# A change to a kernel

A Trainium2 kernel in Tile for eight cores. Each change is traced through the code before it is run; then its result is given, and at the end why.

## The inputs

From the reference program:

~~~python
kernel_name = 'mk_cond_resid_d4_seqx_r2_4bebe5'
~~~

The reference program's inputs, by name, type and shape, before any split over the cores:

~~~text
x: bfloat16 [32, 128, 2048]
cond_128: bfloat16 [32, 128]
fside_S_0: bfloat16 [128]
L0_cond_W0: bfloat16 [128, 128]
L0_cond_b0: bfloat16 [128]
L0_cond_W1: bfloat16 [128, 128]
L0_cond_b1: bfloat16 [128]
L0_cond_W2: bfloat16 [128, 8]
L0_cond_b2: bfloat16 [8]
L0_cond_weight: bfloat16 [8, 128, 128, 1]
L0_cond_bias_k: bfloat16 [8, 128]
L1_cond_weight: bfloat16 [128, 32, 9]
L1_cond_c_weight: bfloat16 [128, 128]
L2_cond_W0: bfloat16 [128, 128]
L2_cond_b0: bfloat16 [128]
L2_cond_W1: bfloat16 [128, 128]
L2_cond_b1: bfloat16 [128]
L2_cond_W2: bfloat16 [128, 8]
L2_cond_b2: bfloat16 [8]
L2_cond_weight: bfloat16 [8, 128, 128, 1]
L2_cond_bias_k: bfloat16 [8, 128]
L3_cond_W0: bfloat16 [128, 128]
L3_cond_b0: bfloat16 [128]
L3_cond_W1: bfloat16 [128, 128]
L3_cond_b1: bfloat16 [128]
L3_cond_W2: bfloat16 [128, 8]
L3_cond_b2: bfloat16 [8]
L3_cond_weight: bfloat16 [8, 128, 128, 1]
L3_cond_bias_k: bfloat16 [8, 128]
~~~

## The kernel

This version passes the check below. Lines that stand in the diff are not repeated here, as marked.

~~~python
from concourse import mybir, bass
from concourse.libnrt import PhysicalAddress, get_dma_mask_from_physical, logical_to_physical_core_id
from concourse.masks import make_identity
BF = mybir.dt.bfloat16
F32 = mybir.dt.float32
# ... lines 6 to 18 stand in the diff
        "cond_128": (("core_a", "core_b", "hbm"), None),
    }
# ... lines 21 to 257 stand in the diff
                    for i, (b, h0, n) in enumerate(ROUNDS):
                        nc.sync.dma_start(out=out[b][:, h0 : h0 + n], in_=mine[b][:, h0 : h0 + n])
                        cc.wait_inc(cc.sems[i], ENGINES_TO_RANK0, acquire=[recv[i][:]])
                        nc.sync.dma_start(out=outv[b][:, 1:8, h0 : h0 + n], in_=recv[i][:])
                else:
                    dst = logical_to_physical_core_id(arm.logical - rank, arm.node_id_4 & 1, trn_type="TRN2")
                    mask = get_dma_mask_from_physical(arm.pa.phys, dst)
                    assert bin(mask).count("1") == (16 if rank < 4 else 8), (rank, mask)
                    for i, (b, h0, n) in enumerate(ROUNDS):
                        cc.remote_dma(
                            recv[i][:, rank - 1, :], mine[b][:, h0 : h0 + n], remote_sem=cc.sems[i],
                            pid=PhysicalAddress.from_phys(dst).pnc, routing_id=arm.pa.rid, dma_engine_mask=mask,
                        )
~~~

## The check

Each version is built for the chip and then run in the instruction-level simulator with its race detector on. The run must end, and the outputs must be finite and agree with the reference within bounds. A version can fail by a data race, a semaphore race, a deadlock, NaN or inf, wrong values, a read of memory that it has not written, or a refusal by the build. The simulator fills memory that was never written with NaN and refuses most reads of bytes that still belong to an earlier tile. Tile gives a tile its slot at its first write; tiles of one tag take their slots in the order in which the code first writes them, while other ready work may be reordered; a deadlock over slots is found when the kernel is built.

## Change 1, to the kernel above

~~~diff
--- before.py
+++ after.py
@@ -6,13 +6,16 @@
 ACT = mybir.ActivationFunctionType
 ALU = mybir.AluOpType
 AX = mybir.AxisListType
+ET = mybir.EngineType
 NB = 4
 H = 2048
+X0 = 1040
 CH = [(0, 256), (256, 512), (768, 512), (1280, 512), (1792, 256)]
 ROUNDS = [(0, 0, 256), (0, 256, 512), (0, 768, 512), (0, 1280, 512), (0, 1792, 256),
           (1, 0, 768), (1, 768, 512), (1, 1280, 768),
           (2, 0, 1280), (2, 1280, 768), (3, 0, 1280), (3, 1280, 768)]
 ENGINES_TO_RANK0 = 3 * 16 + 4 * 8
+NETS = {0: "L0", 2: "L2", 3: "L3"}
 def input_shard_spec():
     return {
         "x": (("core_a", "core_b", "hbm"), None, None),
@@ -21,237 +24,337 @@
 def kernel(tc, ins, outs):
     nc = tc.nc
     x, out = ins["x"], outs[0]
+    V, S, T, G = nc.vector, nc.scalar, nc.tensor, nc.gpsimd
     with (
         tc.sbuf_pool(name="sbuf", bufs=1) as P,
         tc.sbuf_pool(name="work", bufs=3) as W,
         tc.psum_pool(name="pz", bufs=2) as PZ,
         tc.psum_pool(name="py", bufs=2) as PY,
-        nc.allow_non_contiguous_dma(reason="a transposed 4 x 128 load"),
+        nc.allow_non_contiguous_dma(reason="a transposed 4 x 128 load and columns"),
+        tc.manual_schedule(engines={ET.PE, ET.Activation, ET.DVE, ET.Pool, ET.SP}),
     ):
         recv = [P.tile([128, 7, n], BF, name=f"recv{i}") for i, (_, _, n) in enumerate(ROUNDS)]
         mine = [P.tile([128, H], BF, name=f"mine{b}") for b in range(NB)]
+        onesK = P.tile([128, 512], BF, name="onesK")
+        V.memset(onesK[:], 1.0 / 128)
+        dummy = P.tile([128, 1], BF, name="dummy")
+        S.activation(dummy[:], onesK[:, 0:1], ACT.Gelu)
+        xt = P.tile([128, NB, H + 2], BF, name="xt")
+        V.memset(xt[:, :, 0:1], 0.0)
+        V.memset(xt[:, :, H + 1 : H + 2], 0.0)
+        Z = P.tile([128, NB, 2, H + 8], BF, name="Z")
+        V.memset(Z[:, :, :, 0:4], 0.0)
+        V.memset(Z[:, :, :, H + 3 : H + 8], 0.0)
+        wd = P.tile([128, 10, 2, 32], BF, name="wd")
+        V.memset(wd[:, 9, :, :], 0.0)
+        E2 = P.tile([128, NB, 136], BF, name="E2")
+        V.memset(E2[:], 0.0)
+        def load(eng, name, shape, src):
+            t = P.tile(shape, BF, name=name)
+            eng.dma_start(out=t[:], in_=src)
+            return t
+        col = lambda k: ins[k][:].unsqueeze(1)
+        wview = lambda n: ins[f"{n}_cond_weight"][:, :, :, :].rearrange("k (h l) i one -> (k h) (l i one)", l=8)
+        bkview = lambda n: ins[f"{n}_cond_bias_k"][:, :].unsqueeze(1).broadcast_to([8, 16, 128])
+        w0, w1, w2, b0, b1, b2, wt, bk = ({} for _ in range(8))
+        def lw0(e, g): w0[g] = load(e, f"w0_{g}", [128, 128], ins[f"{NETS[g]}_cond_W0"][:, :])
+        def lw1(e, g): w1[g] = load(e, f"w1_{g}", [128, 128], ins[f"{NETS[g]}_cond_W1"][:, :])
+        def lw2(e, g): w2[g] = load(e, f"w2_{g}", [128, 8], ins[f"{NETS[g]}_cond_W2"][:, :])
+        def lb0(e, g): b0[g] = load(e, f"b0_{g}", [128, 1], col(f"{NETS[g]}_cond_b0"))
+        def lb1(e, g): b1[g] = load(e, f"b1_{g}", [128, 1], col(f"{NETS[g]}_cond_b1"))
+        def lb2(e, g): b2[g] = load(e, f"b2_{g}", [128, 8], ins[f"{NETS[g]}_cond_b2"][:].unsqueeze(0).broadcast_to([128, 8]))
+        def lwt(e, g): wt[g] = load(e, f"wt_{g}", [128, 1024], wview(NETS[g]))
+        def lbk(e, g): bk[g] = load(e, f"bk_{g}", [128, 128], bkview(NETS[g]))
+        Y = nc.sync
+        condT = load(Y, "condT", [128, NB], ins["cond_128"][:, :].rearrange("b d -> d b"))
+        lw0(Y, 0)
+        lw1(Y, 0)
+        lw2(Y, 0)
+        lwt(Y, 0)
+        wn = load(Y, "wn", [128, 288], ins["L1_cond_weight"][:, :, :].rearrange("o i t -> o (i t)"))
+        Y.dma_start(out=xt[:, 0, 1 : 1 + X0], in_=x[0][:, 0:X0])
+        lbk(Y, 0)
+        lw0(Y, 2)
+        lw0(Y, 3)
+        lw1(Y, 2)
+        lw1(Y, 3)
+        lwt(Y, 2)
+        lwt(Y, 3)
+        cwn = load(Y, "cwn", [128, 128], ins["L1_cond_c_weight"][:, :])
+        lbk(Y, 2)
+        lbk(Y, 3)
+        Y.dma_start(out=xt[:, 0, 1 + X0 : 1 + H], in_=x[0][:, X0:H])
+        Y.dma_start(out=xt[:, 1, 1 : 1 + H], in_=x[1])
+        Y.dma_start(out=xt[:, 2:4, 1 : 1 + H], in_=x[2:4, :, :].rearrange("b c h -> c b h"))
+        lb0(G, 0)
+        lb1(G, 0)
+        lb2(G, 0)
+        ident = P.tile([128, 128], BF, name="ident")
+        make_identity(nc, ident[:])
+        lb0(G, 2)
+        lb0(G, 3)
+        lw2(G, 2)
+        lw2(G, 3)
+        lb1(G, 2)
+        lb1(G, 3)
+        lb2(G, 2)
+        lb2(G, 3)
+        fs = load(G, "fs", [128, 1], col("fside_S_0"))
+        w2r, b2r = {}, {}
+        def prep(g):
+            w2r[g] = P.tile([128, 128], BF, name=f"w2r{g}")
+            V.tensor_copy(out=w2r[g][:].rearrange("p (k h) -> p k h", h=16), in_=w2[g][:].unsqueeze(2).broadcast_to([128, 8, 16]))
+            b2r[g] = P.tile([128, 128], BF, name=f"b2r{g}")
+            V.tensor_copy(out=b2r[g][:].rearrange("p (k h) -> p k h", h=16), in_=b2[g][:].unsqueeze(2).broadcast_to([128, 8, 16]))
+        def mm_h(ps, ws, nets, rhs):
+            for a, g in enumerate(nets):
+                r = condT[:] if rhs is None else rhs[:, a * NB : a * NB + NB]
+                T.matmul(ps[:, a * NB : a * NB + NB], lhsT=ws[g][:], rhs=r, start=True, stop=True)
+        def gelu(dst, ps, bs, nets):
+            for a, g in enumerate(nets):
+                s = slice(a * NB, a * NB + NB)
+                S.activation(dst[:, s], ps[:, s], ACT.Gelu, bias=bs[g][:])
+        def mm_lg(lg, nets, h2):
+            for a, g in enumerate(nets):
+                s = slice(a * NB, a * NB + NB)
+                T.matmul(lg[:, s, 0:8], lhsT=onesK[:, 0:128], rhs=b2[g][:].unsqueeze(1).broadcast_to([128, NB, 8]), start=True, stop=False)
+                for b in range(NB):
+                    c = a * NB + b
+                    T.matmul(lg[:, c, 0:8], lhsT=h2[:, c : c + 1].broadcast_to([128, 128]), rhs=w2[g][:], start=False, stop=b == NB - 1)
+                T.matmul(lg[:, s, 8], lhsT=b2r[g][:], rhs=onesK[:, 0:NB], start=True, stop=False)
+                T.matmul(lg[:, s, 8], lhsT=w2r[g][:], rhs=h2[:, s], start=False, stop=True)
+        def softmax_e(lg, n, tag):
+            mx = P.tile([128, n], F32, name=f"mx{tag}")
+            V.reduce_max(out=mx[:], in_=lg, axis=AX.X)
+            sh = P.tile([128, n, 9], F32, name=f"sh{tag}")
+            V.tensor_tensor(out=sh[:], in0=lg, in1=mx[:].unsqueeze(2).broadcast_to([128, n, 9]), op=ALU.subtract)
+            th = P.tile([128, n, 9], F32, name=f"th{tag}")
+            S.activation(th[:], sh[:], ACT.Tanh, scale=0.5)
+            dn = P.tile([128, n, 9], F32, name=f"dn{tag}")
+            V.tensor_scalar(out=dn[:], in0=th[:], scalar1=-1.0, scalar2=1.0, op0=ALU.mult, op1=ALU.add)
+            ex = P.tile([128, n, 9], F32, name=f"ex{tag}")
+            V.scalar_tensor_tensor(out=ex[:], in0=th[:], scalar=1.0, in1=dn[:], op0=ALU.add, op1=ALU.divide)
+            return ex
+        def softmax_r(ex, n, tag):
+            rs = P.tile([128, n], F32, name=f"rs{tag}")
+            V.reduce_sum(out=rs[:], in_=ex[:, :, 0:8], axis=AX.X)
+            V.reciprocal(out=rs[:], in_=rs[:])
+            return rs
+        def spread(dst, att):
+            V.tensor_tensor(out=dst, in0=mask16[:].unsqueeze(1).broadcast_to([128, NB, 16]),
+                            in1=att.unsqueeze(2).broadcast_to([128, NB, 16]), op=ALU.mult)
+        sm = PZ.tile([128, 2, 512], F32, name="sm", tag="z")
+        for _ in range(5):
+            T.matmul(sm[:, 1, :], lhsT=onesK[:, 0:128], rhs=onesK[:], start=True, stop=True)
+        h1a = P.tile([128, NB], BF, name="h1a")
+        h2a = P.tile([128, NB], BF, name="h2a")
+        mm_h(sm[:, 0, 0:4], w0, [0], None)
+        gelu(h1a, sm[:, 0, 0:4], b0, [0])
+        mm_h(sm[:, 0, 4:8], w1, [0], h1a)
+        gelu(h2a, sm[:, 0, 4:8], b1, [0])
+        mask16 = P.tile([128, 16], BF, name="mask16")
+        mask64 = P.tile([128, 64], BF, name="mask64")
+        gm = P.tile([128, 2], F32, name="gm")
+        prep(0)
+        lga = sm[:, 0, 16:52].rearrange("p (b k) -> p b k", k=9)
+        mm_lg(lga, [0], h2a)
+        with nc.allow_low_precision(reason="sums of one 1 and zeros"):
+            V.tensor_reduce(out=mask16[:], in_=ident[:].rearrange("p (k j) -> p j k", j=16), axis=AX.X, op=ALU.add)
+        exa = softmax_e(lga, NB, "a")
+        L0 = P.tile([128, NB, 16], BF, name="L0")
+        spread(L0[:], exa[:, :, 8])
+        bkd = P.tile([128, 2, 2, 64], BF, name="bkd")
+        S.activation(bkd[:], bk[0][:].rearrange("p (q c) -> p q c", q=2).unsqueeze(2).broadcast_to([128, 2, 2, 64]), ACT.Copy)
+        rsa = softmax_r(exa, NB, "a")
+        ap0 = PY.tile([128, NB, 16, 8], F32, name="ap0", tag="y")
+        for l in range(8):
+            T.matmul(ap0[:, :, :, l], lhsT=wt[0][:, 128 * l : 128 * l + 128], rhs=L0[:], start=True, stop=True)
+        cp0 = sm[:, 0, 64:72].rearrange("p (q b) -> p q b", q=2)
+        for q in range(2):
+            T.matmul(cp0[:, q, :], lhsT=bkd[:, q, :, :].rearrange("p s c -> p (s c)"), rhs=L0[:, :, 0], start=True, stop=True)
+        BT = P.tile([128, NB, 128], BF, name="BT")
+        c0 = P.tile([128, 2, NB], F32, name="c0")
+        def make_bt(b):
+            V.scalar_tensor_tensor(out=BT[:, b, :], in0=ap0[:, b, :, :].rearrange("p h l -> p (h l)"), scalar=rsa[:, b : b + 1],
+                                   in1=ident[:], op0=ALU.mult, op1=ALU.add)
+        make_bt(0)
+        V.tensor_tensor(out=c0[:], in0=cp0, in1=rsa[:].unsqueeze(1).broadcast_to([128, 2, NB]), op=ALU.mult)
+        with nc.allow_low_precision(reason="sums of one 1 and zeros"):
+            V.tensor_reduce(out=mask64[:], in_=ident[:].rearrange("p (k j) -> p j k", j=64), axis=AX.X, op=ALU.add)
+        V.tensor_reduce(out=gm[:], in_=ident[:].rearrange("p (a g j) -> p g a j", g=2, j=32), axis=AX.XY, op=ALU.add)
+        wn3 = wn[:].rearrange("o (i t) -> o t i", t=9)
+        V.tensor_scalar(out=wd[:, 0:9, 0, :], in0=wn3, scalar1=gm[:, 0:1], scalar2=None, op0=ALU.mult)
+        S.activation(wd[:, 0:9, 1, :], wn3, ACT.Copy, scale=gm[:, 1:2])
+        w4 = wd[:, 4, :, :].rearrange("o g i -> o (g i)")
+        V.tensor_add(out=w4, in0=w4, in1=mask64[:])
+        STEPS = [(b, j) for b in range(NB) for j in range(len(CH))]
+        zps, yps, y1s, ops = {}, {}, {}, {}
+        def span(i):
+            b, j = STEPS[i]
+            h0, n = CH[j]
+            lo = 3 if j == 0 else h0 + 8
+            hi = H + 4 if j == len(CH) - 1 else h0 + n + 8
+            return b, j, h0, n, lo, hi
+        def s1(i):
+            if i >= len(STEPS):
+                return
+            b, j, h0, n, lo, hi = span(i)
+            zp = zps[i] = PZ.tile([128, 2, 512], F32, name="zp", tag="z")
+            for q in range(2):
+                for s in range(2):
+                    T.matmul(zp[64 * s : 64 * s + 64, q, 0 : hi - lo], lhsT=BT[:, b, 64 * q : 64 * q + 64],
+                             rhs=xt[:, b, lo - 3 + s : hi - 3 + s], start=True, stop=True)
+        def addb(eng, dst, src, bias):
+            if eng is S:
+                S.activation(dst, src, ACT.Identity, bias=bias)
+            else:
+                V.tensor_scalar(out=dst, in0=src, scalar1=bias, scalar2=None, op0=ALU.add)
+        def zev(i, engs):
+            if i >= len(STEPS):
+                return
+            b, j, h0, n, lo, hi = span(i)
+            zp = zps[i]
+            m = hi - lo
+            a = 1 if j == 0 else 0
+            e = 1 if j == len(CH) - 1 else 0
+            for q in range(2):
+                addb(engs[q], Z[:, b, q, lo + a : hi - e], zp[:, q, a : m - e], c0[:, q, b : b + 1])
+            for q in range(2):
+                if a:
+                    addb(engs[1], Z[64:128, b, q, lo : lo + 1], zp[64:128, q, 0:1], c0[64:128, q, b : b + 1])
+                if e:
+                    addb(engs[1], Z[0:64, b, q, hi - 1 : hi], zp[0:64, q, m - 1 : m], c0[0:64, q, b : b + 1])
+        def conv(i):
+            b, j, h0, n, lo, hi = span(i)
+            yp = yps[i] = PY.tile([128, 512], F32, name="yp", tag="y")
+            for p in range(5):
+                for q in range(2):
+                    T.matmul(yp[64 * q : 64 * q + 64, 0:n], lhsT=cw[:, p, 64 * q : 64 * q + 64],
+                             rhs=Z[:, b, q, h0 + 2 * p : h0 + 2 * p + n], start=(p == 0), stop=(p == 4))
+        def halves(engs, n):
+            return [(engs[0], 0, n)] if len(engs) == 1 else [(engs[0], 0, n // 2), (engs[1], n // 2, n)]
+        def y1ev(i, engs):
+            b, j, h0, n, lo, hi = span(i)
+            y1 = y1s[i] = W.tile([128, 512], BF, name="y1")
+            for e, u, v in halves(engs, n):
+                addb(e, y1[:, u:v], yps[i][:, u:v], cb[:, b : b + 1])
+        def s3(i):
+            if i < 0:
+                return
+            b, j, h0, n, lo, hi = span(i)
+            op = ops[i] = PY.tile([128, 512], F32, name="op", tag="o")
+            for q in range(2):
+                T.matmul(op[64 * q : 64 * q + 64, 0:n], lhsT=MT[:, b, 64 * q : 64 * q + 64], rhs=y1s[i][:, 0:n], start=True, stop=True)
+        def oev(i, engs):
+            if i < 0:
+                return
+            b, j, h0, n, lo, hi = span(i)
+            for e, u, v in halves(engs, n):
+                addb(e, mine[b][:, h0 + u : h0 + v], ops[i][:, u:v], d[:, b : b + 1])
+        s1(0)
+        zev(0, (S, V))
+        tp = PY.tile([128, 6, 128], BF, name="tp", tag="y")
+        for p in range(5):
+            T.transpose(tp[:, p, :], wd[:, 2 * p : 2 * p + 2, :, :].rearrange("o s g i -> o (s g i)"), ident[:])
+        cw = P.tile([128, 6, 128], BF, name="cw")
+        V.tensor_copy(out=cw[:, 0:2, :], in_=tp[:, 0:2, :])
+        S.activation(cw[:, 2:5, :], tp[:, 2:5, :], ACT.Copy)
+        h1b = P.tile([128, 2 * NB], BF, name="h1b")
+        h2b = P.tile([128, 2 * NB], BF, name="h2b")
+        mm_h(sm[:, 1, 0:8], w0, [2, 3], None)
+        gelu(h1b, sm[:, 1, 0:8], b0, [2, 3])
+        conv(0)
+        mm_h(sm[:, 1, 8:16], w1, [2, 3], h1b)
+        gelu(h2b, sm[:, 1, 8:16], b1, [2, 3])
+        prep(2)
+        prep(3)
+        T.transpose(tp[:, 5, :], cwn[:], ident[:])
+        V.tensor_copy(out=cw[:, 5, :], in_=tp[:, 5, :])
+        lgb = sm[:, 1, 16:88].rearrange("p (b k) -> p b k", k=9)
+        mm_lg(lgb, [2, 3], h2b)
+        exb = softmax_e(lgb, 2 * NB, "b")
+        spread(E2[:, :, 7:135].rearrange("p b (j e) -> p b j e", e=8)[:, :, :, 0], exb[:, 0:NB, 8])
+        L3 = P.tile([128, NB, 16], BF, name="L3")
+        spread(L3[:], exb[:, NB : 2 * NB, 8])
+        rsb = softmax_r(exb, 2 * NB, "b")
+        cbp = sm[:, 0, 80:84]
+        T.matmul(cbp, lhsT=cw[:, 5, :], rhs=condT[:], start=True, stop=True)
+        cb = P.tile([128, NB], F32, name="cb")
+        V.tensor_scalar(out=cb[:], in0=cbp, scalar1=fs[:], scalar2=None, op0=ALU.add) if False else V.tensor_tensor(
+            out=cb[:], in0=cbp, in1=fs[:].broadcast_to([128, NB]), op=ALU.add)
+        y1ev(0, (S, V))
+        A2 = P.tile([128, NB, 128], BF, name="A2")
+        A3T = P.tile([128, NB, 128], BF, name="A3T")
+        MT = P.tile([128, NB, 128], BF, name="MT")
+        q1 = PY.tile([128, 512], F32, name="q1", tag="o")
+        q2 = PY.tile([128, NB, 16, 8], F32, name="q2", tag="o")
+        def agg2(dst, b):
+            for l in range(8):
+                T.matmul(dst, lhsT=E2[:, b, 7 - l : 135 - l], rhs=wt[2][:, 128 * l : 128 * l + 128], start=(l == 0), stop=(l == 7))
+        def ev_a(dst, src, r):
+            V.scalar_tensor_tensor(out=dst, in0=src, scalar=rsb[:, r : r + 1], in1=ident[:], op0=ALU.mult, op1=ALU.add)
+        agg2(q1[:, 0:128], 0)
+        ev_a(A2[:, 0, :], q1[:, 0:128], 0)
+        for l in range(8):
+            T.matmul(q2[:, :, :, l], lhsT=wt[3][:, 128 * l : 128 * l + 128], rhs=L3[:], start=True, stop=True)
+        a3v = lambda b: q2[:, b, :, :].rearrange("p h l -> p (h l)")
+        ev_a(A3T[:, 0, :], a3v(0), NB)
+        T.matmul(q1[:, 128:256], lhsT=A2[:, 0, :], rhs=A3T[:, 0, :], start=True, stop=True)
+        S.activation(MT[:, 0, :], q1[:, 128:256], ACT.Copy)
+        T.matmul(q1[:, 256:260], lhsT=bk[2][:], rhs=E2[:, :, 7], start=True, stop=True)
+        a2 = P.tile([128, NB], BF, name="a2")
+        V.tensor_tensor(out=a2[:], in0=q1[:, 256:260], in1=rsb[:, 0:NB], op=ALU.mult)
+        T.matmul(q1[:, 260:264], lhsT=bk[3][:], rhs=L3[:, :, 0], start=True, stop=True)
+        a3 = P.tile([128, NB], F32, name="a3")
+        V.tensor_tensor(out=a3[:], in0=q1[:, 260:264], in1=rsb[:, NB : 2 * NB], op=ALU.mult)
+        d = P.tile([128, NB], F32, name="d")
+        def make_d(b):
+            T.matmul(q1[:, 264 + b : 265 + b], lhsT=A3T[:, b, :], rhs=a2[:, b : b + 1], start=True, stop=True)
+            V.tensor_tensor(out=d[:, b : b + 1], in0=q1[:, 264 + b : 265 + b], in1=a3[:, b : b + 1], op=ALU.add)
+        make_d(0)
+        s3(0) if False else None
+        s1(1)
+        zev(1, (S, V))
+        for b in range(1, NB):
+            ev_a(A3T[:, b, :], a3v(b), NB + b)
+        for b in range(1, NB):
+            make_d(b)
+        s3(0)
+        oev(0, (S, V))
+        for b in range(1, NB):
+            make_bt(b)
+        s1(2)
+        zev(2, (S, S))
+        conv(1)
+        y1ev(1, (V,))
+        s3(1)
+        oev(1, (V,))
+        for i in range(2, len(STEPS)):
+            conv(i)
+            y1ev(i, (V,))
+            if i == 2:
+                q3 = PY.tile([128, NB, 128], F32, name="q3", tag="o")
+                for b in range(1, NB):
+                    agg2(q3[:, b, :], b)
+                for b in range(1, NB):
+                    ev_a(A2[:, b, :], q3[:, b, :], b)
+            if i == 3:
+                q4 = PY.tile([128, NB, 128], F32, name="q4", tag="o")
+                for b in range(1, NB):
+                    T.matmul(q4[:, b, :], lhsT=A2[:, b, :], rhs=A3T[:, b, :], start=True, stop=True)
+                S.activation(MT[:, 1:NB, :], q4[:, 1:NB, :], ACT.Copy)
+            if i > 2:
+                s3(i - 1)
+                oev(i - 1, (V,))
+            s1(i + 1)
+            zev(i + 1, (S, S))
+        s3(len(STEPS) - 1)
+        oev(len(STEPS) - 1, (S, V))
+        outv = out[:, :, :].rearrange("(r b) p n -> b p r n", b=NB)
         with tc.collective(
             replica_groups=[list(range(8))], shared_outs=[t[:] for t in recv], sems=len(ROUNDS)
         ) as cc:
-            def load(eng, name, shape, src, dtype=BF):
-                t = P.tile(shape, dtype, name=name)
-                eng.dma_start(out=t[:], in_=src)
-                return t
-            row = lambda k: ins[k][:].unsqueeze(0)
-            wview = lambda k: ins[k][:, :, :, :].rearrange("k (h l) i one -> (k h) (l i one)", l=8)
-            bkview = lambda k: ins[k][:, :].unsqueeze(1).broadcast_to([8, 16, 128])
-            w0, w1, w2, b0, b1, b2, wt, bk = ({} for _ in range(8))
-            condT = load(nc.scalar, "condT", [128, NB], ins["cond_128"][:, :].rearrange("b d -> d b"))
-            w0[0] = load(nc.sync, "w0_0", [128, 128], ins["L0_cond_W0"][:, :])
-            b0[0] = load(nc.scalar, "b0_0", [1, 128], row("L0_cond_b0"))
-            w1[0] = load(nc.sync, "w1_0", [128, 128], ins["L0_cond_W1"][:, :])
-            b1[0] = load(nc.scalar, "b1_0", [1, 128], row("L0_cond_b1"))
-            wt[0] = load(nc.sync, "wt_0", [128, 1024], wview("L0_cond_weight"))
-            w2[0] = load(nc.gpsimd, "w2_0", [128, 8], ins["L0_cond_W2"][:, :])
-            b2[0] = load(nc.gpsimd, "b2_0", [1, 8], row("L0_cond_b2"))
-            wn = load(nc.sync, "wn", [128, 288], ins["L1_cond_weight"][:, :, :].rearrange("o i t -> o (i t)"))
-            xt = [P.tile([128, H + 2], BF, name=f"x{b}") for b in range(NB)]
-            nc.sync.dma_start(out=xt[0][:, 1:1025], in_=x[0][:, 0:1024])
-            nc.sync.dma_start(out=xt[0][:, 1025:2049], in_=x[0][:, 1024:2048])
-            bk[0] = load(nc.gpsimd, "bk_0", [128, 128], bkview("L0_cond_bias_k"))
-            cwn = load(nc.gpsimd, "cwn", [128, 128], ins["L1_cond_c_weight"][:, :])
-            fs = load(nc.gpsimd, "fs", [1, 128], row("fside_S_0"))
-            for g, n in ((2, "L2"), (3, "L3")):
-                w0[g] = load(nc.sync, f"w0_{g}", [128, 128], ins[f"{n}_cond_W0"][:, :])
-                b0[g] = load(nc.gpsimd, f"b0_{g}", [1, 128], row(f"{n}_cond_b0"))
-                w1[g] = load(nc.sync, f"w1_{g}", [128, 128], ins[f"{n}_cond_W1"][:, :])
-                b1[g] = load(nc.gpsimd, f"b1_{g}", [1, 128], row(f"{n}_cond_b1"))
-                w2[g] = load(nc.gpsimd, f"w2_{g}", [128, 8], ins[f"{n}_cond_W2"][:, :])
-                b2[g] = load(nc.gpsimd, f"b2_{g}", [1, 8], row(f"{n}_cond_b2"))
-                wt[g] = load(nc.sync, f"wt_{g}", [128, 1024], wview(f"{n}_cond_weight"))
-                bk[g] = load(nc.gpsimd, f"bk_{g}", [128, 128], bkview(f"{n}_cond_bias_k"))
-            for b in range(1, NB):
-                nc.sync.dma_start(out=xt[b][:, 1 : H + 1], in_=x[b])
-            ones = P.tile([1, 128], BF, name="ones")
-            nc.vector.memset(ones[:], 1.0)
-            ident = P.tile([128, 128], BF, name="ident")
-            make_identity(nc, ident[:])
-            mask16 = P.tile([128, 16], BF, name="mask16")
-            mask64 = P.tile([128, 64], BF, name="mask64")
-            with nc.allow_low_precision(reason="sums of one 1 and zeros"):
-                nc.vector.tensor_reduce(out=mask16[:], in_=ident[:].rearrange("p (k j) -> p j k", j=16), axis=AX.X, op=ALU.add)
-                nc.vector.tensor_reduce(out=mask64[:], in_=ident[:].rearrange("p (k j) -> p j k", j=64), axis=AX.X, op=ALU.add)
-            Z = [P.tile([128, 2, H + 8], BF, name=f"z{b}") for b in range(NB)]
-            for b in range(NB):
-                nc.gpsimd.memset(xt[b][:, 0:1], 0.0)
-                nc.gpsimd.memset(xt[b][:, H + 1 : H + 2], 0.0)
-                nc.gpsimd.memset(Z[b][:, :, 0:4], 0.0)
-                nc.gpsimd.memset(Z[b][:, :, H + 3 : H + 8], 0.0)
-            E2 = P.tile([128, NB, 136], BF, name="E2")
-            nc.gpsimd.memset(E2[:], 0.0)
-            wd = P.tile([128, 5, 2, 2, 32], BF, name="wd")
-            nc.gpsimd.memset(wd[:], 0.0)
-            wn3 = wn[:].rearrange("o (i t) -> o t i", t=9)
-            for g in range(4):
-                r = slice(32 * g, 32 * g + 32)
-                nc.gpsimd.tensor_copy(
-                    out=wd[r, 0:4, :, g % 2, :], in_=wn3[r, 0:8, :].rearrange("o (p s) i -> o p s i", s=2))
-                nc.gpsimd.tensor_copy(out=wd[r, 4, 0, g % 2, :], in_=wn3[r, 8, :])
-            nc.gpsimd.tensor_add(
-                out=wd[:, 2, 0, :, :].rearrange("o g i -> o (g i)"),
-                in0=wd[:, 2, 0, :, :].rearrange("o g i -> o (g i)"), in1=mask64[:])
-            w2r, b2r = {}, {}
-            for g in (0, 2, 3):
-                w2r[g] = P.tile([128, 128], BF, name=f"w2r{g}")
-                nc.gpsimd.tensor_copy(out=w2r[g][:].rearrange("p (k h) -> p k h", h=16),
-                                      in_=w2[g][:].unsqueeze(2).broadcast_to([128, 8, 16]))
-                b2r[g] = P.tile([1, 128], BF, name=f"b2r{g}")
-                nc.gpsimd.tensor_copy(out=b2r[g][:].rearrange("p (k h) -> p k h", h=16),
-                                      in_=b2[g][:].unsqueeze(2).broadcast_to([1, 8, 16]))
-            bkd = P.tile([128, 2, 2, 64], BF, name="bkd")
-            nc.gpsimd.tensor_copy(out=bkd[:], in_=bk[0][:].rearrange("p (q c) -> p q c", q=2).unsqueeze(2).broadcast_to([128, 2, 2, 64]))
-            def routing(nets, tag):
-                G = len(nets)
-                hp = PZ.tile([128, G * NB], F32, name=f"hp{tag}", tag="z")
-                for a, g in enumerate(nets):
-                    s = slice(a * NB, a * NB + NB)
-                    nc.tensor.matmul(hp[:, s], lhsT=w0[g][:], rhs=condT[:], start=True, stop=False)
-                    nc.tensor.matmul(hp[:, s], lhsT=b0[g][:], rhs=ones[:, 0:NB], start=False, stop=True)
-                h1 = P.tile([128, G * NB], BF, name=f"h1{tag}")
-                nc.scalar.activation(h1[:], hp[:], ACT.Gelu)
-                hq = PZ.tile([128, G * NB], F32, name=f"hq{tag}", tag="z")
-                for a, g in enumerate(nets):
-                    s = slice(a * NB, a * NB + NB)
-                    nc.tensor.matmul(hq[:, s], lhsT=w1[g][:], rhs=h1[:, s], start=True, stop=False)
-                    nc.tensor.matmul(hq[:, s], lhsT=b1[g][:], rhs=ones[:, 0:NB], start=False, stop=True)
-                h2 = P.tile([128, G * NB], BF, name=f"h2{tag}")
-                nc.scalar.activation(h2[:], hq[:], ACT.Gelu)
-                lg = PZ.tile([128, G * NB, 9], F32, name=f"lg{tag}", tag="z")
-                for a, g in enumerate(nets):
-                    s = slice(a * NB, a * NB + NB)
-                    for b in range(NB):
-                        c = a * NB + b
-                        nc.tensor.matmul(lg[:, c, 0:8], lhsT=ones[:], rhs=b2[g][:], start=True, stop=False)
-                        nc.tensor.matmul(lg[:, c, 0:8], lhsT=h2[:, c : c + 1].broadcast_to([128, 128]), rhs=w2[g][:],
-                                         start=False, stop=True)
-                    nc.tensor.matmul(lg[:, s, 8], lhsT=b2r[g][:], rhs=ones[:, 0:NB], start=True, stop=False)
-                    nc.tensor.matmul(lg[:, s, 8], lhsT=w2r[g][:], rhs=h2[:, s], start=False, stop=True)
-                mx = P.tile([128, G * NB], F32, name=f"mx{tag}")
-                nc.vector.reduce_max(out=mx[:], in_=lg[:], axis=AX.X)
-                sh = P.tile([128, G * NB, 9], F32, name=f"sh{tag}")
-                nc.vector.tensor_tensor(out=sh[:], in0=lg[:], in1=mx[:].unsqueeze(2).broadcast_to([128, G * NB, 9]), op=ALU.subtract)
-                th = P.tile([128, G * NB, 9], F32, name=f"th{tag}")
-                nc.scalar.activation(th[:], sh[:], ACT.Tanh, scale=0.5)
-                dn = P.tile([128, G * NB, 9], F32, name=f"dn{tag}")
-                nc.vector.tensor_scalar(out=dn[:], in0=th[:], scalar1=-1.0, scalar2=1.0, op0=ALU.mult, op1=ALU.add)
-                nc.vector.reciprocal(out=dn[:], in_=dn[:])
-                ex = P.tile([128, G * NB, 9], F32, name=f"ex{tag}")
-                nc.vector.scalar_tensor_tensor(out=ex[:], in0=th[:], scalar=1.0, in1=dn[:], op0=ALU.add, op1=ALU.mult)
-                rs = P.tile([128, G * NB], F32, name=f"rs{tag}")
-                nc.vector.reduce_sum(out=rs[:], in_=ex[:, :, 0:8], axis=AX.X)
-                nc.vector.reciprocal(out=rs[:], in_=rs[:])
-                return ex, rs
-            def spread(dst, att):
-                nc.vector.tensor_tensor(
-                    out=dst, in0=mask16[:].unsqueeze(1).broadcast_to([128, NB, 16]),
-                    in1=att.unsqueeze(2).broadcast_to([128, NB, 16]), op=ALU.mult)
-            ex0, rs0 = routing([0], "a")
-            L0 = P.tile([128, NB, 16], BF, name="L0")
-            spread(L0[:], ex0[:, :, 8])
-            ap0 = PY.tile([128, NB, 16, 8], F32, name="ap0", tag="y")
-            for l in range(8):
-                nc.tensor.matmul(ap0[:, :, :, l], lhsT=wt[0][:, 128 * l : 128 * l + 128], rhs=L0[:], start=True, stop=True)
-            cp0 = PY.tile([128, 2, NB], F32, name="cp0", tag="o")
-            for q in range(2):
-                nc.tensor.matmul(cp0[:, q, :], lhsT=bkd[:, q, :, :].rearrange("p s c -> p (s c)"),
-                                 rhs=L0[:, :, 0], start=True, stop=True)
-            BT = [P.tile([128, 128], BF, name=f"BT{b}") for b in range(NB)]
-            c0 = P.tile([128, 2, NB], F32, name="c0")
-            def make_bt(b):
-                nc.vector.scalar_tensor_tensor(
-                    out=BT[b][:], in0=ap0[:, b, :, :].rearrange("p h l -> p (h l)"), scalar=rs0[:, b : b + 1], in1=ident[:],
-                    op0=ALU.mult, op1=ALU.add)
-            make_bt(0)
-            nc.vector.tensor_tensor(out=c0[:], in0=cp0[:], in1=rs0[:].unsqueeze(1).broadcast_to([128, 2, NB]), op=ALU.mult)
-            for b in range(1, NB):
-                make_bt(b)
-            tp = PZ.tile([128, 6, 128], BF, name="tp", tag="z")
-            for p in range(5):
-                nc.tensor.transpose(tp[:, p, :], wd[:, p, :, :, :].rearrange("o s g i -> o (s g i)"), ident[:])
-            nc.tensor.transpose(tp[:, 5, :], cwn[:], ident[:])
-            cw = P.tile([128, 6, 128], BF, name="cw")
-            nc.vector.tensor_copy(out=cw[:], in_=tp[:])
-            cbp = PY.tile([128, NB], F32, name="cbp", tag="o")
-            nc.tensor.matmul(cbp[:], lhsT=cw[:, 5, :], rhs=condT[:], start=True, stop=False)
-            nc.tensor.matmul(cbp[:], lhsT=fs[:], rhs=ones[:, 0:NB], start=False, stop=True)
-            cb = P.tile([128, NB], F32, name="cb")
-            nc.vector.tensor_copy(out=cb[:], in_=cbp[:])
-            ex2, rs2 = routing([2, 3], "b")
-            at = P.tile([128, 2, NB], F32, name="at")
-            nc.vector.tensor_tensor(out=at[:].rearrange("p a b -> p (a b)"), in0=ex2[:, :, 8], in1=rs2[:], op=ALU.mult)
-            spread(E2[:, :, 7:135].rearrange("p b (j e) -> p b j e", e=8)[:, :, :, 0], at[:, 0, :])
-            L3 = P.tile([128, NB, 16], BF, name="L3")
-            spread(L3[:], at[:, 1, :])
-            ap2 = PY.tile([128, NB, 128], F32, name="ap2", tag="y")
-            ap3 = PY.tile([128, NB, 16, 8], F32, name="ap3", tag="o")
-            for b in range(NB):
-                for l in range(8):
-                    nc.tensor.matmul(ap2[:, b, :], lhsT=E2[:, b, 7 - l : 135 - l], rhs=wt[2][:, 128 * l : 128 * l + 128],
-                                     start=(l == 0), stop=(l == 7))
-            for l in range(8):
-                nc.tensor.matmul(ap3[:, :, :, l], lhsT=wt[3][:, 128 * l : 128 * l + 128], rhs=L3[:], start=True, stop=True)
-            identb = ident[:].unsqueeze(1).broadcast_to([128, NB, 128])
-            A2 = P.tile([128, NB, 128], BF, name="A2")
-            nc.vector.tensor_tensor(out=A2[:], in0=ap2[:], in1=identb, op=ALU.add)
-            A3T = P.tile([128, NB, 128], BF, name="A3T")
-            nc.vector.tensor_tensor(out=A3T[:], in0=ap3[:].rearrange("p b h l -> p b (h l)"), in1=identb, op=ALU.add)
-            mp = PY.tile([128, NB, 128], F32, name="mp", tag="y")
-            for b in range(NB):
-                nc.tensor.matmul(mp[:, b, :], lhsT=A2[:, b, :], rhs=A3T[:, b, :], start=True, stop=True)
-            MT = P.tile([128, NB, 128], BF, name="MT")
-            nc.vector.tensor_copy(out=MT[:], in_=mp[:])
-            a2p = PY.tile([128, NB], F32, name="a2p", tag="o")
-            nc.tensor.matmul(a2p[:], lhsT=bk[2][:], rhs=E2[:, :, 7], start=True, stop=True)
-            a2 = P.tile([128, NB], BF, name="a2")
-            nc.vector.tensor_copy(out=a2[:], in_=a2p[:])
-            dp = PY.tile([128, NB], F32, name="dp", tag="o")
-            nc.tensor.matmul(dp[:], lhsT=bk[3][:], rhs=L3[:, :, 0], start=True, stop=False)
-            for b in range(NB):
-                nc.tensor.matmul(dp[:, b : b + 1], lhsT=A3T[:, b, :], rhs=a2[:, b : b + 1], start=False, stop=(b == NB - 1))
-            d = P.tile([128, NB], F32, name="d")
-            nc.vector.tensor_copy(out=d[:], in_=dp[:])
-            for b in range(NB):
-                for j, (h0, n) in enumerate(CH):
-                    lo = 3 if j == 0 else h0 + 8
-                    hi = H + 4 if j == len(CH) - 1 else h0 + n + 8
-                    m = hi - lo
-                    zp = PZ.tile([128, 2, 512], F32, name="zp", tag="z")
-                    for q in range(2):
-                        for s in range(2):
-                            nc.tensor.matmul(zp[64 * s : 64 * s + 64, q, 0:m], lhsT=BT[b][:, 64 * q : 64 * q + 64],
-                                             rhs=xt[b][:, lo - 3 + s : hi - 3 + s], start=True, stop=True)
-                    for q in range(2):
-                        bias = c0[:, q, b : b + 1]
-                        if j == 0:
-                            nc.scalar.activation(Z[b][0:64, q, lo + 1 : hi], zp[0:64, q, 1:m], ACT.Identity, bias=bias[0:64])
-                            nc.vector.tensor_scalar(out=Z[b][64:128, q, lo:hi], in0=zp[64:128, q, 0:m], scalar1=bias[64:128],
-                                                    scalar2=None, op0=ALU.add)
-                        elif j == len(CH) - 1:
-                            nc.scalar.activation(Z[b][0:64, q, lo:hi], zp[0:64, q, 0:m], ACT.Identity, bias=bias[0:64])
-                            nc.vector.tensor_scalar(out=Z[b][64:128, q, lo : hi - 1], in0=zp[64:128, q, 0 : m - 1], scalar1=bias[64:128],
-                                                    scalar2=None, op0=ALU.add)
-                        else:
-                            nc.scalar.activation(Z[b][:, q, lo:hi], zp[:, q, 0:m], ACT.Identity, bias=bias)
-                    yp = PY.tile([128, 512], F32, name="yp", tag="y")
-                    for p in range(5):
-                        for q in range(2):
-                            nc.tensor.matmul(yp[64 * q : 64 * q + 64, 0:n], lhsT=cw[:, p, 64 * q : 64 * q + 64],
-                                             rhs=Z[b][:, q, h0 + 2 * p : h0 + 2 * p + n], start=(p == 0), stop=(p == 4))
-                    y1 = W.tile([128, 512], BF, name="y1")
-                    nc.vector.tensor_scalar(out=y1[:, 0:n], in0=yp[:, 0:n], scalar1=cb[:, b : b + 1], scalar2=None, op0=ALU.add)
-                    op = PY.tile([128, 512], F32, name="op", tag="o")
-                    for q in range(2):
-                        nc.tensor.matmul(op[64 * q : 64 * q + 64, 0:n], lhsT=MT[:, b, 64 * q : 64 * q + 64], rhs=y1[:, 0:n],
-                                         start=True, stop=True)
-                    nc.vector.tensor_scalar(out=mine[b][:, h0 : h0 + n], in0=op[:, 0:n], scalar1=d[:, b : b + 1], scalar2=None,
-                                            op0=ALU.add)
-            outv = out[:, :, :].rearrange("(r b) p n -> b p r n", b=NB)
-            for arm in tc.SwitchCoreId([mybir.EngineType.Pool, mybir.EngineType.SP], n=512):
+            for arm in tc.SwitchCoreId([ET.Pool, ET.SP], n=512):
                 rank = arm.logical % 8
                 if rank == 0:
                     cc.wait_entry_barrier(synchronizes=[recv[0][:]])
~~~

### Trace

1. Hunks in order.
- Header: adds `ET`, `X0 = 1040` and `NETS`; `CH` and `ROUNDS` are unchanged.
- Pools: `PZ` and `PY` keep `bufs=2`. `tc.manual_schedule(engines={ET.PE, ET.Activation, ET.DVE, ET.Pool, ET.SP})` is added, so all five engines keep the order of the code.
- Setup: `xt` and `Z` become single tiles. `onesK`, `dummy` and a new layout of `wd` appear. Biases are loaded as columns or broadcast rows, and loads move to SP and Pool.
- Routing: split into `prep`, `mm_h`, `gelu`, `mm_lg`, `softmax_e` and `softmax_r`, over one PSUM tile `sm` (tag z, two banks).
- Aggregates: `ap0` (tag y) stays, `cp0` moves into `sm`, `tp` moves from tag z to tag y. `make_bt(0)` runs early and `make_bt(1..3)` late.
- Main loop: becomes `s1`, `zev`, `conv`, `y1ev`, `s3`, `oev` over 20 steps. `q1`, `q2`, `q3`, `q4` and `op` share tag o.
- Collective: now wraps only the sends and rank 0's waits and stores, after all compute.

2. PSUM space. Tag z holds `[128, 2, 512]` F32, 4096 B or two banks, times 2 slots, so 4 banks. Tag y holds at most 2048 B (`ap0` is 4·16·8·4 = 2048; `tp` is 6·128·2 = 1536, padded to a bank), 2 slots, 2 banks. Tag o is likewise 2 banks. The sum is 8, and the Trainium skill's PSUM page gives 8 banks per partition. It fits exactly.

3. SBUF space. The big tiles keep their sizes: `recv` 7·8192·2 = 114688 B, `mine` 16384, `xt` 16400, `Z` 32896. The new tiles are small. Growth is a few KiB at most, from a sum near 200000 B against about 212992 usable.

4. Halo writes of `Z`. Step 0: lo=3, hi=264, m=261, a=1. The main write covers columns 4..263 on both halves, and a second one covers column 3 on partitions 64:128. Partitions 0:64 keep the zero of `Z[:, :, :, 0:4]` there. A middle step, j=1: lo=264, hi=776, m=512. The last, j=4: lo=1800, hi=2052, m=252; the main write stops at 2050 and column 2051 is added on partitions 0:64, while the upper half keeps its memset zero from H+3 = 2051. Every column that `conv` reads is written.

5. Logit accumulation. `mm_lg` opens with `start=True` over columns 0:8 of four samples, with `onesK` at 1/128 over 128 equal rows of `b2`, which gives b2 itself. Four matmuls with `start=False` then add. The column-8 group's `start=True` clears bits only after the first group is complete, and cleared bits do not alter data. Sums are right.

6. Tag z in issue order: `sm`, `zp` 0, `zp` 1, and so on. Is `sm` finished before `s1(1)` needs a slot? Its last users are the `cbp` matmul and the `cb` add, both ahead of `s1(1)` in the code, and neither depends on `zp` 1. `zp` 0 is last read in `zev(0, (S, V))`, also ahead of `s1(1)` in the code. No cycle on this tag.

7. Tag o: `q1`, `q2`, then `op` 0 in `s3(0)`. `q1` is last used in `make_d(3)`, `q2` in `ev_a(A3T[:, 3, :], ...)`; both precede `s3(0)`. `op` 1 takes the other slot. `q3` at i=2 follows `oev(0)`. `q4` at i=3 follows `oev(1)`, and `op` 2 follows the reads of `q3`. This order can be carried out.

8. Tag y in order of first write: `ap0` (slot 0), `tp` (slot 1), `yp` 0 in `conv(0)`. The third tile needs one of the first two to be done. Which one is done by `conv(0)`?
- `ap0` is read by `make_bt(0)` early, but also by `for b in range(1, NB): make_bt(b)`, which stands after `oev(0, (S, V))`.
- `tp` gets five transposes before `conv(0)`, but its sixth, `T.transpose(tp[:, 5, :], cwn[:], ident[:])`, and the read `V.tensor_copy(out=cw[:, 5, :], in_=tp[:, 5, :])` stand after `conv(0)`.
So three tiles are live over two slots.

9. Can `tp` be released while `conv(0)` waits? On PE, the first matmul of `conv(0)` writes `yp` and needs the slot. The sixth transpose follows it on the same engine, and PE is in the manual schedule, so it cannot come forward. `tp`'s release needs that transpose and the DVE copy after it. PE would wait for itself.

10. Can `ap0` be released instead? `make_bt(1)` is a DVE instruction. In DVE order `y1ev(0, (S, V))` precedes it, and its V half reads `yps[0][:, 256//2:256]`, which `conv(0)` writes. DVE holds `y1ev(0)` until `conv(0)` is done, so `make_bt(1..3)` cannot run first. `conv(0)` waits for `make_bt(3)`, which waits for `y1ev(0)`, which waits for `conv(0)`. This way is closed too.

11. Does another line lend a slot? `PY` has `bufs=2`, and tag o has its own slots, so an idle `q1` slot does not help. A tile gets its slot at its first write and holds it until its last accessor, so reading only part of `ap0` early does not free it. The earlier code had `tp` under tag z and all four `make_bt` calls before any `yp`; the move of both, with `tp`'s sixth transpose and its copy after `conv(0)`, created the third live tile.

12. Remaining places. `wd[:, 9, :, :]` is zeroed before the fifth transpose reads slots 8 and 9. `cb`, `MT` and `d` are assigned before the functions using them are called. `tp` in bf16 has a transpose output of even runs. `scalar_tensor_tensor` reads at most one PSUM operand (`ap0`, `q1`, `q2` or `q3` beside SBUF `ident`). GpSimd touches only SBUF and DMA. No refusal is seen.

13. Weighing. The only fault found is the slot cycle on tag y at `conv(0)`. It depends on no timing: the kept order of PE and DVE makes it certain, and it is met while the kernel is built, before any value exists. Forecast: the build will report a deadlock over the `y` slots. The remaining doubt is whether `manual_schedule` holds the engine order as strictly as its name and engine list say.

Verdict before the run: it deadlocks (chance of passing: 5 in 100).

### Result

The version deadlocked.

~~~text
concourse.bass_interp.DeadlockException: Deadlock detected!
Tile yp_291 (needed by I-292, InstMatmult from kernel.py::232) is waiting for a slot of tag 'y' of pool 'py' (bufs=2); all of that tag's slots are held by ap0_247, tp_276.
If the tiles on a line above must be live at the same time, raise bufs= for their tag or give some of them another tag.
Core 0, ins I-293, InstMatmult from kernel.py::232 deadlocked waiting for instruction I-292, InstMatmult from kernel.py::232 to start in instruction I-293
Core 0, ins I-294, InstMatmult from kernel.py::232 deadlocked waiting for instruction I-292, InstMatmult from kernel.py::232 to start in instruction I-294
Core 0, ins I-298, InstMatmult from kernel.py::232 deadlocked waiting for instruction I-297, InstMatmult from kernels/tile_own_f
~~~

## Trying a fix

Steps 8 to 10 found it: the message's `yp_291`, needed by I-292, is step 8's third tile, with `ap0_247` and `tp_276` on both slots. The late sixth transpose must leave `tp`. A tile of tag `o`, still empty then, holds it and keeps both delayed parts late.

~~~diff
--- before.py
+++ after.py
@@ -269,6 +269,7 @@
         prep(2)
         prep(3)
-        T.transpose(tp[:, 5, :], cwn[:], ident[:])
-        V.tensor_copy(out=cw[:, 5, :], in_=tp[:, 5, :])
+        tc5 = PY.tile([128, 128], BF, name="tc5", tag="o")
+        T.transpose(tc5[:], cwn[:], ident[:])
+        V.tensor_copy(out=cw[:, 5, :], in_=tc5[:])
         lgb = sm[:, 1, 16:88].rearrange("p (b k) -> p b k", k=9)
         mm_lg(lgb, [2, 3], h2b)
~~~

With the patch the last readers of `tp` are the two copies into `cw[:, 0:5, :]`, both ahead of `conv(0)`, so `yp` 0 takes its slot while `ap0` keeps the other. Tag `o` now starts with `tc5`, `q1`, `q2`; `q2` waits only for the early copy out of `tc5`. Its slots stay one bank each, so PSUM remains at 8 banks. The remaining risk is a second fault, in values or in the collective, hidden so far by the build's stop. Chance of passing: 82 in 100.

The patched version stopped with an error in the simulator.

~~~text
concourse.bass_interp.WorkerFailure: Worker process crashed during simulation: 1 (exit code 1), 2 (exit code 1), 3 (exit code 1), 4 (exit code 1), 5 (exit code 1), 6 (exit code 1), 7 (exit code 1), 8 (exit code 1)
Worker 1 raised NotImplementedError: DVE TensorScalarPtr wait:S[DVE_88]>=13 out=[dt.float32@exa_238_set:[[36, 128], [1, 36]]] in=[dt.float32@tha_234_set:[[36, 128], [1, 36]], 1, dt.float32@dna_236_set:[[36, 128], [1, 36]]] op0=AluOpType.add reverse0=False op1=AluOpType.divide reverse1=False apply_transpose=False is_tensor_scalar_addr=False is_scalar_tensor_tensor=True is_tensor_tensor_scan=False negate_second_output=False  update:S[DVE_88]++1 layer=timed_kernel: divide has no VectorE implementation on trn2 (neuron-cc rejects it); use GpSimd
(The other workers' errors are in this exception's `raised`, and on stderr.)
~~~

### A second try, on top of the first

The slot deadlock is gone: the first try's cause and patch held, and the simulator now runs into a fault that the deadlock hid. The message names the VectorE instruction that writes `exa` from `tha`, 1 and `dna`, with op0 add and op1 divide, and says that divide has no VectorE implementation on trn2. That is the `V.scalar_tensor_tensor` in `softmax_e`, whose `op1=ALU.divide` came with change 1. The kernel before it took `reciprocal` of `dn` in place and used `op1=ALU.mult`. The repair has to give the same quotient, (th + 1) / (1 - th), from supported operations, on the same engine. Restoring those two lines in `softmax_e` mends the call for `exa` and the later one for `exb`; no other printed line divides.

~~~diff
--- before.py
+++ after.py
@@ -134,5 +134,6 @@
             V.tensor_scalar(out=dn[:], in0=th[:], scalar1=-1.0, scalar2=1.0, op0=ALU.mult, op1=ALU.add)
             ex = P.tile([128, n, 9], F32, name=f"ex{tag}")
-            V.scalar_tensor_tensor(out=ex[:], in0=th[:], scalar=1.0, in1=dn[:], op0=ALU.add, op1=ALU.divide)
+            V.reciprocal(out=dn[:], in_=dn[:])
+            V.scalar_tensor_tensor(out=ex[:], in0=th[:], scalar=1.0, in1=dn[:], op0=ALU.add, op1=ALU.mult)
             return ex
         def softmax_r(ex, n, tag):
~~~

Both operations stood in the version that passes, on the same shapes and dtype, so the refusal should go. After the shift by the maximum, `th` is at most 0 and `dn` lies between 1 and 2, so the reciprocal is finite. The added instruction takes no memory and keeps the DVE order, so no slot cycle can come back. What remains is a later fault, since the run stopped in the first softmax: wrong values or an ordering fault in the collective. Chance of passing: 82 in 100.

The patched version passed the check.

The last run confirms both hunks together under the check, but not on a chip. The first try's run had already shown the slot cycle gone, and the second try's run shows that reciprocal and multiply clear the refusal. The patch cures both faults without adding cross-engine order. It gives up only the fused divide, for one more DVE instruction per softmax. `tp` keeps an unused sixth slice, which could be cut; its slot stays one bank.

## Why change 1 failed

By Tile's rule and the first message, a tile takes its slot at its first write and frees it after its last accessor. Before the change, `tp` under tag `z` and all four `make_bt` calls ahead of any `yp` kept tag `y` within two slots.

The second fault's rule is in the second message: VectorE has no divide on trn2. `reciprocal` followed by `ALU.mult` had kept the first kernel clear of it.

On a chip. The build stops while the instructions are being ordered, so no program exists and nothing reaches a chip.

The trace in hindsight. Steps 8 to 10 decided the deadlock and hold. Recounted: 4 + 2 + 2 banks; halo columns 4 to 263 and 2051; the DVE half of `y1ev(0)` reads columns 128 to 255.

Step 12 is wrong where it says "No refusal is seen": it did not test `op1=ALU.divide` in `softmax_e`, which the simulator refused once the cycle was gone. So step 13's "The only fault found" was one of two. The forecast was right all the same, since the deadlock comes first.

Step 3 gives "a sum near 200000" without adding it up. Its four printed tiles come to 180368 B, and the passing run shows that the rest fits. Step 13 left open whether `manual_schedule` holds engine order; the first message fits that it does.

To carry over. When a change fixes engine order by hand and moves a tile to another tag or delays one of its accessors, list for each first write of that tag the last accessor of every earlier tile, and check that enough of them can finish without waiting for that write, whether through data or through engine order. Count late partial accesses, such as one leftover transpose, as holding the whole slot. Then check each newly used ALU operation against its engine, since a deadlock at build hides a refusal in the simulator.
